# A change to a kernel

A Trainium2 kernel in Tile for eight cores. Each change is traced through the code before it is run; then its result is given, and at the end why.

## The inputs

From the reference program:

~~~python
kernel_name = 'mk_prb_d1_jaxref_r8_150ec5'
~~~

The reference program's inputs, by name, type and shape, before any split over the cores:

~~~text
L0_attn_X: bfloat16 [32, 256, 128]
L0_attn_Wq: bfloat16 [128, 128]
L0_attn_Wk: bfloat16 [128, 128]
L0_attn_Wv: bfloat16 [128, 128]
L0_attn_Wo: bfloat16 [128, 128]
L0_attn_We: bfloat16 [16, 128]
L0_ffn_gate_w: bfloat16 [8, 128]
L0_ffn_w1: bfloat16 [512, 8, 128]
L0_ffn_b1: bfloat16 [8, 512]
L0_ffn_w2: bfloat16 [128, 8, 512]
L0_ffn_b2: bfloat16 [8, 128]
~~~

## The kernel

This version passes the check below.

~~~python
import concourse.bass as bass
import concourse.tile as tile
from concourse import mybir
BF = mybir.dt.bfloat16
F32 = mybir.dt.float32
ALU = mybir.AluOpType
ACT = mybir.ActivationFunctionType
AX = mybir.AxisListType
NB, S, D, H, DK, DE = 4, 256, 128, 16, 8, 16
NT = NB * S // 128
E, F = 8, 512
SCALE = 1.0 / (DK ** 0.5)
def input_shard_spec():
    return {"L0_attn_X": (("core_a", "core_b", "hbm"), None, None)}
def kernel(tc, ins, outs):
    nc = tc.nc
    out = outs[0]
    X = ins["L0_attn_X"]
    with (
        tc.sbuf_pool(name="const", bufs=1) as cp,
        tc.sbuf_pool(name="work", bufs=3) as wp,
        tc.sbuf_pool(name="probs", bufs=4) as pp,
        tc.psum_pool(name="ps_s", bufs=2) as ps_s,
        tc.psum_pool(name="ps_o", bufs=1) as ps_o,
        tc.psum_pool(name="ps_m", bufs=2) as ps_m,
    ):
        x_sb = cp.tile([128, NT, D], BF, name="x_sb")
        Xv = X[:, :, :].rearrange("b (t p) d -> p (b t) d", p=128)
        nc.sync.dma_start(out=x_sb[:, 0:4, :], in_=Xv[:, 0:4, :])
        nc.scalar.dma_start(out=x_sb[:, 4:8, :], in_=Xv[:, 4:8, :])
        wnat = cp.tile([128, 4, D], BF, name="wnat")
        nc.sync.dma_start(out=wnat[:, 0, :], in_=ins["L0_attn_Wq"][:, :])
        nc.scalar.dma_start(out=wnat[:, 1, :], in_=ins["L0_attn_Wk"][:, :])
        wegn = cp.tile([24, D], BF, name="wegn")
        nc.sync.dma_start(out=wegn[0:16, :], in_=ins["L0_attn_We"][:, :])
        nc.sync.dma_start(out=wegn[16:24, :], in_=ins["L0_ffn_gate_w"][:, :])
        nc.scalar.dma_start(out=wnat[:, 2, :], in_=ins["L0_attn_Wv"][:, :])
        nc.sync.dma_start(out=wnat[:, 3, :], in_=ins["L0_attn_Wo"][:, :])
        b1n = cp.tile([E, F], BF, name="b1n")
        nc.sync.dma_start(out=b1n[:], in_=ins["L0_ffn_b1"][:, :])
        b2n = cp.tile([E, D], BF, name="b2n")
        nc.sync.dma_start(out=b2n[:], in_=ins["L0_ffn_b2"][:, :])
        w1n = cp.tile([128, 4, E, D], BF, name="w1n")
        nc.sync.dma_start(out=w1n[:], in_=ins["L0_ffn_w1"][:, :, :].rearrange("(c p) e d -> p c e d", p=128))
        w2n = cp.tile([128, E, F], BF, name="w2n")
        nc.sync.dma_start(out=w2n[:], in_=ins["L0_ffn_w2"][:, :, :])
        ident = cp.tile([128, 128], BF, name="ident")
        nc.gpsimd.memset(ident[:], 1.0)
        nc.gpsimd.affine_select(out=ident[:], in_=ident[:], pattern=[[-1, 128]], compare_op=ALU.is_equal,
                                fill=0.0, base=0, channel_multiplier=1)
        aq = cp.tile([128, H, 32], BF, name="aq")
        ak = cp.tile([128, H, 32], BF, name="ak")
        nc.gpsimd.memset(aq[:], 0.0)
        nc.gpsimd.memset(ak[:], 0.0)
        vaug = cp.tile([128, NT, H, DK + 1], BF, name="vaug")
        nc.gpsimd.memset(vaug[:, :, :, DK:DK + 1], 1.0)
        epsb = cp.tile([128, 1], F32, name="epsb")
        nc.gpsimd.memset(epsb[:], 1e-5)
        iota8 = cp.tile([128, E], F32, name="iota8")
        nc.gpsimd.iota(iota8[:], pattern=[[1, E]], base=0, channel_multiplier=0, allow_small_or_imprecise_dtypes=True)
        st = cp.tile([128, NT, 6], F32, name="st")
        mv = cp.tile([128, NT, 2], F32, name="mv")
        rstd = cp.tile([128, NT], F32, name="rstd")
        xn = cp.tile([128, NT, D], BF, name="xn")
        xnT = cp.tile([128, NT, 128], BF, name="xnT")
        for hf in range(2):
            ts = range(hf * 4, hf * 4 + 4)
            sl = slice(hf * 4, hf * 4 + 4)
            for t in ts:
                nc.vector.bn_stats(out=st[:, t, :], in_=x_sb[:, t, :])
                nc.vector.bn_aggr(out=mv[:, t, :], in_=st[:, t, :])
            nc.scalar.activation(out=rstd[:, sl], in_=mv[:, sl, 1], func=ACT.Sqrt, bias=epsb[:])
            nc.vector.reciprocal(out=rstd[:, sl], in_=rstd[:, sl])
            for t in ts:
                nc.vector.tensor_scalar(out=xn[:, t, :], in0=x_sb[:, t, :], scalar1=mv[:, t, 0:1],
                                        scalar2=rstd[:, t:t + 1], op0=ALU.subtract, op1=ALU.mult)
            tp = ps_m.tile([128, 4, 128], BF, name="tp")
            for i, t in enumerate(ts):
                nc.tensor.transpose(tp[:, i, :], xn[:, t, :], ident[:])
            nc.vector.tensor_copy(out=xnT[:, sl, :], in_=tp[:])
        wvT = cp.tile([128, D], BF, name="wvT")
        woT = cp.tile([128, D], BF, name="woT")
        gT = cp.tile([128, E], BF, name="gT")
        tw = ps_m.tile([128, 5, 128], BF, name="tw", tag="tp")
        nc.tensor.transpose(tw[:, 0, :], wnat[:, 0, :], ident[:])
        nc.tensor.transpose(tw[:, 1, :], wnat[:, 1, :], ident[:])
        nc.tensor.transpose(tw[:, 2, :], wnat[:, 2, :], ident[:])
        nc.tensor.transpose(tw[:, 3, :], wnat[:, 3, :], ident[:])
        nc.tensor.transpose(tw[:, 4, 0:24], wegn[:], ident[0:24, 0:24])
        nc.vector.tensor_copy(out=aq[:, :, 0:DK], in_=tw[:, 0, :].rearrange("p (h r) -> p h r", h=H))
        nc.vector.tensor_copy(out=ak[:, :, 0:DK], in_=tw[:, 1, :].rearrange("p (h r) -> p h r", h=H))
        nc.vector.tensor_scalar(out=aq[:, :, DK:DK + DE], in0=tw[:, 4:5, 0:DE].to_broadcast([128, H, DE]),
                                scalar1=0.1 / SCALE, scalar2=None, op0=ALU.mult)
        nc.vector.tensor_copy(out=ak[:, :, DK:DK + DE], in_=tw[:, 4:5, 0:DE].to_broadcast([128, H, DE]))
        nc.vector.tensor_copy(out=wvT[:], in_=tw[:, 2, :])
        nc.vector.tensor_copy(out=woT[:], in_=tw[:, 3, :])
        nc.vector.tensor_copy(out=gT[:], in_=tw[:, 4, DE:DE + E])
        lg_ps = ps_m.tile([128, NT, E], F32, name="lg_ps", tag="tp")
        for t in range(NT):
            nc.tensor.matmul(lg_ps[:, t, :], lhsT=xnT[:, t, :], rhs=gT[:], start=True, stop=True)
        lg = cp.tile([128, NT, E], F32, name="lg")
        nc.vector.tensor_copy(out=lg[:], in_=lg_ps[:])
        mx = cp.tile([128, NT, 8], F32, name="mx")
        mi = cp.tile([128, NT, 8], mybir.dt.uint32, name="mi")
        for t in range(NT):
            nc.vector.max(out=mx[:, t, :], in_=lg[:, t, :])
            nc.vector.max_index(out=mi[:, t, :], in_max=mx[:, t, :], in_values=lg[:, t, :])
        mif = cp.tile([128, NT, 2], F32, name="mif")
        nc.vector.tensor_copy(out=mif[:], in_=mi[:, :, 0:2])
        ex = cp.tile([128, NT, E], F32, name="ex")
        nc.vector.tensor_tensor(out=ex[:], in0=mx[:], in1=mx[:, :, 0:1].to_broadcast([128, NT, E]), op=ALU.subtract)
        nc.scalar.activation(out=ex[:], in_=ex[:], func=ACT.Exp)
        pr = cp.tile([128, NT, 2], F32, name="pr")
        sm = cp.tile([128, NT], F32, name="sm")
        nc.vector.tensor_reduce(out=sm[:], in_=ex[:], axis=AX.X, op=ALU.add)
        nc.vector.reciprocal(out=sm[:], in_=sm[:])
        nc.vector.tensor_tensor(out=pr[:], in0=ex[:, :, 0:2], in1=sm[:].unsqueeze(2).to_broadcast([128, NT, 2]), op=ALU.mult)
        oh1 = cp.tile([128, NT, E], F32, name="oh1")
        oh2 = cp.tile([128, NT, E], F32, name="oh2")
        io = iota8[:].unsqueeze(1).to_broadcast([128, NT, E])
        nc.vector.tensor_tensor(out=oh1[:], in0=io, in1=mif[:, :, 0:1].to_broadcast([128, NT, E]), op=ALU.is_equal)
        nc.vector.tensor_tensor(out=oh2[:], in0=io, in1=mif[:, :, 1:2].to_broadcast([128, NT, E]), op=ALU.is_equal)
        nc.vector.tensor_tensor(out=oh1[:], in0=oh1[:], in1=pr[:, :, 0:1].to_broadcast([128, NT, E]), op=ALU.mult)
        nc.vector.tensor_tensor(out=oh2[:], in0=oh2[:], in1=pr[:, :, 1:2].to_broadcast([128, NT, E]), op=ALU.mult)
        gate = cp.tile([128, NT, E], F32, name="gate")
        nc.vector.tensor_tensor(out=gate[:], in0=oh1[:], in1=oh2[:], op=ALU.add)
        gateb = cp.tile([128, NT, E], BF, name="gateb")
        nc.vector.tensor_copy(out=gateb[:], in_=gate[:])
        gateT = cp.tile([E, NT, 128], BF, name="gateT")
        gt_ps = ps_m.tile([E, NT, 128], BF, name="gt_ps", tag="tp")
        for t in range(NT):
            nc.tensor.transpose(gt_ps[:, t, :], gateb[:, t, :], ident[:])
        nc.vector.tensor_copy(out=gateT[:], in_=gt_ps[:])
        for hf in range(2):
            vp = ps_m.tile([128, 4, D], F32, name="vp", tag="tp")
            for i in range(4):
                nc.tensor.matmul(vp[:, i, :], lhsT=xnT[:, hf * 4 + i, :], rhs=wvT[:], start=True, stop=True)
            nc.vector.tensor_copy(out=vaug[:, hf * 4:hf * 4 + 4, :, 0:DK],
                                  in_=vp[:].rearrange("p t (h r) -> p t h r", h=H))
        acc = cp.tile([128, NT, D], F32, name="acc")
        qk = cp.tile([128, NB, 4, 2, S], BF, name="qk")
        for b in range(NB):
            av = ps_o.tile([128, 2, H, DK + 1], F32, name="av")
            for g in range(4):
                qp = ps_m.tile([128, 2, S], F32, name="qp", tag="tp")
                rhs = xnT[:, 2 * b:2 * b + 2, :].rearrange("p t q -> p (t q)")
                nc.tensor.matmul(qp[:, 0, :], lhsT=aq[:, 4 * g:4 * g + 4, :].rearrange("p h r -> p (h r)"), rhs=rhs, start=True, stop=True)
                nc.tensor.matmul(qp[:, 1, :], lhsT=ak[:, 4 * g:4 * g + 4, :].rearrange("p h r -> p (h r)"), rhs=rhs, start=True, stop=True)
                nc.vector.tensor_copy(out=qk[:, b, g, :, :], in_=qp[:])
                for jp in range(2):
                    sp = ps_s.tile([128, 2, 2, S], F32, name="sp")
                    for kt in range(2):
                        for jj in range(2):
                            j = jp * 2 + jj
                            nc.tensor.matmul(sp[:, jj, kt, :], lhsT=qk[32 * j:32 * j + 32, b, g, 1, kt * 128:kt * 128 + 128],
                                             rhs=qk[32 * j:32 * j + 32, b, g, 0, :], start=True, stop=True)
                    pt = pp.tile([128, 2, 2, S], BF, name="pt")
                    nc.scalar.activation(out=pt[:], in_=sp[:], func=ACT.Exp, scale=SCALE)
                    for jj in range(2):
                        h = 4 * g + jp * 2 + jj
                        for qt in range(2):
                            for kt in range(2):
                                nc.tensor.matmul(av[:, qt, h, :], lhsT=pt[:, jj, kt, qt * 128:qt * 128 + 128],
                                                 rhs=vaug[:, 2 * b + kt, h, :], start=(kt == 0), stop=(kt == 1))
            rc = wp.tile([128, 2, H], F32, name="rc")
            nc.vector.reciprocal(out=rc[:], in_=av[:, :, :, DK])
            on = wp.tile([128, 2, H, DK], BF, name="on")
            nc.vector.tensor_tensor(out=on[:], in0=av[:, :, :, 0:DK], in1=rc[:].unsqueeze(3).to_broadcast([128, 2, H, DK]), op=ALU.mult)
            ot_ps = ps_m.tile([128, 2, 128], BF, name="ot_ps", tag="tp")
            for qt in range(2):
                nc.tensor.transpose(ot_ps[:, qt, :], on[:, qt, :, :].rearrange("p h r -> p (h r)"), ident[:])
            ot = wp.tile([128, 2, 128], BF, name="ot")
            nc.vector.tensor_copy(out=ot[:], in_=ot_ps[:])
            fin = ps_m.tile([128, 2, D], F32, name="fin", tag="tp")
            for qt in range(2):
                nc.tensor.matmul(fin[:, qt, :], lhsT=ot[:, qt, :], rhs=woT[:], start=True, stop=False)
                nc.tensor.matmul(fin[:, qt, :], lhsT=gateT[:, 2 * b + qt, :], rhs=b2n[:], start=False, stop=True)
            nc.vector.tensor_tensor(out=acc[:, 2 * b:2 * b + 2, :], in0=fin[:], in1=x_sb[:, 2 * b:2 * b + 2, :], op=ALU.add)
        b1T = cp.tile([128, 4, E], F32, name="b1T")
        b1p = ps_m.tile([128, 4, E], BF, name="b1p", tag="tp")
        for c in range(4):
            nc.tensor.transpose(b1p[:, c, :], b1n[:, c * 128:c * 128 + 128], ident[0:E, 0:E])
        nc.vector.tensor_copy(out=b1T[:], in_=b1p[:])
        w1T = cp.tile([128, E, F], BF, name="w1T")
        w2T = cp.tile([128, E, 4, D], BF, name="w2T")
        for e in range(E):
            t1 = ps_m.tile([128, 2, 4, 128], BF, name="t1", tag="tp")
            for c in range(4):
                nc.tensor.transpose(t1[:, 0, c, :], w1n[:, c, e, :], ident[:])
                nc.tensor.transpose(t1[:, 1, c, :], w2n[:, e, c * 128:c * 128 + 128], ident[:])
            nc.vector.tensor_copy(out=w1T[:, e, :], in_=t1[:, 0, :, :].rearrange("p c f -> p (c f)"))
            nc.vector.tensor_copy(out=w2T[:, e, :, :], in_=t1[:, 1, :, :])
        for e in range(E):
            hT = wp.tile([128, 4, NT, 128], BF, name="hT", bufs=2)
            for c in range(4):
                hp = ps_s.tile([128, NT, 128], F32, name="hp", tag="sp")
                for hf in range(2):
                    nc.tensor.matmul(hp[:, hf * 4:hf * 4 + 4, :].rearrange("p t q -> p (t q)"), lhsT=w1T[:, e, c * 128:c * 128 + 128],
                                     rhs=xnT[:, hf * 4:hf * 4 + 4, :].rearrange("p t q -> p (t q)"), start=True, stop=True)
                nc.scalar.activation(out=hT[:, c, :, :], in_=hp[:], func=ACT.Gelu_apprx_tanh, bias=b1T[:, c, e:e + 1])
            for t in range(NT):
                yp = ps_m.tile([128, D], F32, name="yp", tag="tp")
                for c in range(4):
                    nc.tensor.matmul(yp[:], lhsT=hT[:, c, t, :], rhs=w2T[:, e, c, :], start=(c == 0), stop=(c == 3))
                nc.vector.scalar_tensor_tensor(out=acc[:, t, :], in0=yp[:], scalar=gate[:, t, e:e + 1], in1=acc[:, t, :],
                                               op0=ALU.mult, op1=ALU.add)
        ob = cp.tile([128, NT, D], BF, name="ob")
        nc.vector.tensor_copy(out=ob[:], in_=acc[:])
        every = cp.tile([128, 8, NT * D], BF, name="every")
        with tc.collective(replica_groups=[list(range(8))], shared_outs=[every[:]], sems=1) as cc:
            (recv,) = cc.sems
            cc.remote_dma_broadcast_einops(every[:], ob[:].rearrange("p t d -> p (t d)"), remote_sem=recv, repeat="R p f -> S p R f")
            cc.wait_inc(recv, 16, acquire=[every[:]])
        for r in range(8):
            eng = nc.sync if r % 2 == 0 else nc.scalar
            eng.dma_start(out=out[4 * r:4 * r + 4, :, :].rearrange("b (t p) d -> p (b t) d", p=128),
                          in_=every[:, r, :].rearrange("p (t d) -> p t d", d=D))
~~~

## The check

Each version is built for the chip and then run in the instruction-level simulator with its race detector on. The run must end, and the outputs must be finite and agree with the reference within bounds. A version can fail by a data race, a semaphore race, a deadlock, NaN or inf, wrong values, a read of memory that it has not written, or a refusal by the build. The simulator fills memory that was never written with NaN and refuses most reads of bytes that still belong to an earlier tile. Tile gives a tile its slot at its first write; tiles of one tag take their slots in the order in which the code first writes them, while other ready work may be reordered; a deadlock over slots is found when the kernel is built. The race detector takes semaphore waits and drains, with what follows from them, as order. Queue order serves between TensorE's matmuls and transposes, except in the row-tile case below; on another engine it does not order a compute instruction's write after an earlier compute instruction's read, whatever the distance. It also counts as data races, when nothing orders them, two engines on one PSUM bank and 32-partition quadrant, reads included; two matmuls from different row tiles of one tiling mode into one bank and quadrant; and two Pool instructions in which different Q7 cores both read or both write the same 16 partitions, the cores being counted from each operand's start partition. A wait on an engine's compute instruction covers its earlier compute instructions. Most reads of SBUF or PSUM bytes last written under another tensor's name are refused, padding included.

## Change 1, to the kernel above

~~~diff
--- before.py
+++ after.py
@@ -1,152 +1,144 @@
 import concourse.bass as bass
 import concourse.tile as tile
 from concourse import mybir
+from concourse.libnrt import ArmIdentity
+from concourse.kernels.custom_comms.operand import get_peer_info
 BF = mybir.dt.bfloat16
 F32 = mybir.dt.float32
+I32 = mybir.dt.int32
+U32 = mybir.dt.uint32
 ALU = mybir.AluOpType
 ACT = mybir.ActivationFunctionType
 AX = mybir.AxisListType
+ENG = mybir.EngineType
 NB, S, D, H, DK, DE = 4, 256, 128, 16, 8, 16
 NT = NB * S // 128
 E, F = 8, 512
 SCALE = 1.0 / (DK ** 0.5)
+HT = NT // 2
+BLK = 32
+NSC = 10
+NBK = NSC * 128 // BLK
+EW = 2 * F
 def input_shard_spec():
-    return {"L0_attn_X": (("core_a", "core_b", "hbm"), None, None)}
+    ax = ("core_a", "core_b", "hbm")
+    return {"L0_attn_X": (ax, None, None), "L0_ffn_w1": (None, ax, None),
+            "L0_ffn_w2": (None, ax, None), "L0_ffn_b1": (ax, None)}
 def kernel(tc, ins, outs):
     nc = tc.nc
     out = outs[0]
     X = ins["L0_attn_X"]
+    phys = {ArmIdentity(i, n=128).logical: ArmIdentity(i, n=128).pa for i in range(128)}
     with (
         tc.sbuf_pool(name="const", bufs=1) as cp,
         tc.sbuf_pool(name="work", bufs=3) as wp,
-        tc.sbuf_pool(name="probs", bufs=4) as pp,
+        tc.sbuf_pool(name="probs", bufs=5) as pp,
+        tc.tile_pool(name="dram", bufs=1, space=bass.MemoryType.DRAM) as dp,
         tc.psum_pool(name="ps_s", bufs=2) as ps_s,
         tc.psum_pool(name="ps_o", bufs=1) as ps_o,
-        tc.psum_pool(name="ps_m", bufs=2) as ps_m,
+        tc.psum_pool(name="ps_m", bufs=3) as ps_m,
     ):
-        x_sb = cp.tile([128, NT, D], BF, name="x_sb")
-        Xv = X[:, :, :].rearrange("b (t p) d -> p (b t) d", p=128)
-        nc.sync.dma_start(out=x_sb[:, 0:4, :], in_=Xv[:, 0:4, :])
-        nc.scalar.dma_start(out=x_sb[:, 4:8, :], in_=Xv[:, 4:8, :])
-        wnat = cp.tile([128, 4, D], BF, name="wnat")
-        nc.sync.dma_start(out=wnat[:, 0, :], in_=ins["L0_attn_Wq"][:, :])
-        nc.scalar.dma_start(out=wnat[:, 1, :], in_=ins["L0_attn_Wk"][:, :])
-        wegn = cp.tile([24, D], BF, name="wegn")
-        nc.sync.dma_start(out=wegn[0:16, :], in_=ins["L0_attn_We"][:, :])
-        nc.sync.dma_start(out=wegn[16:24, :], in_=ins["L0_ffn_gate_w"][:, :])
-        nc.scalar.dma_start(out=wnat[:, 2, :], in_=ins["L0_attn_Wv"][:, :])
-        nc.sync.dma_start(out=wnat[:, 3, :], in_=ins["L0_attn_Wo"][:, :])
-        b1n = cp.tile([E, F], BF, name="b1n")
-        nc.sync.dma_start(out=b1n[:], in_=ins["L0_ffn_b1"][:, :])
-        b2n = cp.tile([E, D], BF, name="b2n")
-        nc.sync.dma_start(out=b2n[:], in_=ins["L0_ffn_b2"][:, :])
-        w1n = cp.tile([128, 4, E, D], BF, name="w1n")
-        nc.sync.dma_start(out=w1n[:], in_=ins["L0_ffn_w1"][:, :, :].rearrange("(c p) e d -> p c e d", p=128))
-        w2n = cp.tile([128, E, F], BF, name="w2n")
-        nc.sync.dma_start(out=w2n[:], in_=ins["L0_ffn_w2"][:, :, :])
-        ident = cp.tile([128, 128], BF, name="ident")
-        nc.gpsimd.memset(ident[:], 1.0)
-        nc.gpsimd.affine_select(out=ident[:], in_=ident[:], pattern=[[-1, 128]], compare_op=ALU.is_equal,
-                                fill=0.0, base=0, channel_multiplier=1)
-        aq = cp.tile([128, H, 32], BF, name="aq")
-        ak = cp.tile([128, H, 32], BF, name="ak")
-        nc.gpsimd.memset(aq[:], 0.0)
-        nc.gpsimd.memset(ak[:], 0.0)
-        vaug = cp.tile([128, NT, H, DK + 1], BF, name="vaug")
-        nc.gpsimd.memset(vaug[:, :, :, DK:DK + 1], 1.0)
-        epsb = cp.tile([128, 1], F32, name="epsb")
-        nc.gpsimd.memset(epsb[:], 1e-5)
-        iota8 = cp.tile([128, E], F32, name="iota8")
-        nc.gpsimd.iota(iota8[:], pattern=[[1, E]], base=0, channel_multiplier=0, allow_small_or_imprecise_dtypes=True)
-        st = cp.tile([128, NT, 6], F32, name="st")
-        mv = cp.tile([128, NT, 2], F32, name="mv")
-        rstd = cp.tile([128, NT], F32, name="rstd")
-        xn = cp.tile([128, NT, D], BF, name="xn")
-        xnT = cp.tile([128, NT, 128], BF, name="xnT")
-        for hf in range(2):
-            ts = range(hf * 4, hf * 4 + 4)
-            sl = slice(hf * 4, hf * 4 + 4)
-            for t in ts:
-                nc.vector.bn_stats(out=st[:, t, :], in_=x_sb[:, t, :])
-                nc.vector.bn_aggr(out=mv[:, t, :], in_=st[:, t, :])
-            nc.scalar.activation(out=rstd[:, sl], in_=mv[:, sl, 1], func=ACT.Sqrt, bias=epsb[:])
-            nc.vector.reciprocal(out=rstd[:, sl], in_=rstd[:, sl])
-            for t in ts:
-                nc.vector.tensor_scalar(out=xn[:, t, :], in0=x_sb[:, t, :], scalar1=mv[:, t, 0:1],
-                                        scalar2=rstd[:, t:t + 1], op0=ALU.subtract, op1=ALU.mult)
-            tp = ps_m.tile([128, 4, 128], BF, name="tp")
-            for i, t in enumerate(ts):
-                nc.tensor.transpose(tp[:, i, :], xn[:, t, :], ident[:])
-            nc.vector.tensor_copy(out=xnT[:, sl, :], in_=tp[:])
-        wvT = cp.tile([128, D], BF, name="wvT")
-        woT = cp.tile([128, D], BF, name="woT")
-        gT = cp.tile([128, E], BF, name="gT")
-        tw = ps_m.tile([128, 5, 128], BF, name="tw", tag="tp")
-        nc.tensor.transpose(tw[:, 0, :], wnat[:, 0, :], ident[:])
-        nc.tensor.transpose(tw[:, 1, :], wnat[:, 1, :], ident[:])
-        nc.tensor.transpose(tw[:, 2, :], wnat[:, 2, :], ident[:])
-        nc.tensor.transpose(tw[:, 3, :], wnat[:, 3, :], ident[:])
-        nc.tensor.transpose(tw[:, 4, 0:24], wegn[:], ident[0:24, 0:24])
-        nc.vector.tensor_copy(out=aq[:, :, 0:DK], in_=tw[:, 0, :].rearrange("p (h r) -> p h r", h=H))
-        nc.vector.tensor_copy(out=ak[:, :, 0:DK], in_=tw[:, 1, :].rearrange("p (h r) -> p h r", h=H))
-        nc.vector.tensor_scalar(out=aq[:, :, DK:DK + DE], in0=tw[:, 4:5, 0:DE].to_broadcast([128, H, DE]),
-                                scalar1=0.1 / SCALE, scalar2=None, op0=ALU.mult)
-        nc.vector.tensor_copy(out=ak[:, :, DK:DK + DE], in_=tw[:, 4:5, 0:DE].to_broadcast([128, H, DE]))
-        nc.vector.tensor_copy(out=wvT[:], in_=tw[:, 2, :])
-        nc.vector.tensor_copy(out=woT[:], in_=tw[:, 3, :])
-        nc.vector.tensor_copy(out=gT[:], in_=tw[:, 4, DE:DE + E])
-        lg_ps = ps_m.tile([128, NT, E], F32, name="lg_ps", tag="tp")
-        for t in range(NT):
-            nc.tensor.matmul(lg_ps[:, t, :], lhsT=xnT[:, t, :], rhs=gT[:], start=True, stop=True)
-        lg = cp.tile([128, NT, E], F32, name="lg")
-        nc.vector.tensor_copy(out=lg[:], in_=lg_ps[:])
-        mx = cp.tile([128, NT, 8], F32, name="mx")
-        mi = cp.tile([128, NT, 8], mybir.dt.uint32, name="mi")
-        for t in range(NT):
-            nc.vector.max(out=mx[:, t, :], in_=lg[:, t, :])
-            nc.vector.max_index(out=mi[:, t, :], in_max=mx[:, t, :], in_values=lg[:, t, :])
-        mif = cp.tile([128, NT, 2], F32, name="mif")
-        nc.vector.tensor_copy(out=mif[:], in_=mi[:, :, 0:2])
-        ex = cp.tile([128, NT, E], F32, name="ex")
-        nc.vector.tensor_tensor(out=ex[:], in0=mx[:], in1=mx[:, :, 0:1].to_broadcast([128, NT, E]), op=ALU.subtract)
-        nc.scalar.activation(out=ex[:], in_=ex[:], func=ACT.Exp)
-        pr = cp.tile([128, NT, 2], F32, name="pr")
-        sm = cp.tile([128, NT], F32, name="sm")
-        nc.vector.tensor_reduce(out=sm[:], in_=ex[:], axis=AX.X, op=ALU.add)
-        nc.vector.reciprocal(out=sm[:], in_=sm[:])
-        nc.vector.tensor_tensor(out=pr[:], in0=ex[:, :, 0:2], in1=sm[:].unsqueeze(2).to_broadcast([128, NT, 2]), op=ALU.mult)
-        oh1 = cp.tile([128, NT, E], F32, name="oh1")
-        oh2 = cp.tile([128, NT, E], F32, name="oh2")
-        io = iota8[:].unsqueeze(1).to_broadcast([128, NT, E])
-        nc.vector.tensor_tensor(out=oh1[:], in0=io, in1=mif[:, :, 0:1].to_broadcast([128, NT, E]), op=ALU.is_equal)
-        nc.vector.tensor_tensor(out=oh2[:], in0=io, in1=mif[:, :, 1:2].to_broadcast([128, NT, E]), op=ALU.is_equal)
-        nc.vector.tensor_tensor(out=oh1[:], in0=oh1[:], in1=pr[:, :, 0:1].to_broadcast([128, NT, E]), op=ALU.mult)
-        nc.vector.tensor_tensor(out=oh2[:], in0=oh2[:], in1=pr[:, :, 1:2].to_broadcast([128, NT, E]), op=ALU.mult)
-        gate = cp.tile([128, NT, E], F32, name="gate")
-        nc.vector.tensor_tensor(out=gate[:], in0=oh1[:], in1=oh2[:], op=ALU.add)
-        gateb = cp.tile([128, NT, E], BF, name="gateb")
-        nc.vector.tensor_copy(out=gateb[:], in_=gate[:])
-        gateT = cp.tile([E, NT, 128], BF, name="gateT")
-        gt_ps = ps_m.tile([E, NT, 128], BF, name="gt_ps", tag="tp")
-        for t in range(NT):
-            nc.tensor.transpose(gt_ps[:, t, :], gateb[:, t, :], ident[:])
-        nc.vector.tensor_copy(out=gateT[:], in_=gt_ps[:])
-        for hf in range(2):
-            vp = ps_m.tile([128, 4, D], F32, name="vp", tag="tp")
-            for i in range(4):
-                nc.tensor.matmul(vp[:, i, :], lhsT=xnT[:, hf * 4 + i, :], rhs=wvT[:], start=True, stop=True)
-            nc.vector.tensor_copy(out=vaug[:, hf * 4:hf * 4 + 4, :, 0:DK],
-                                  in_=vp[:].rearrange("p t (h r) -> p t h r", h=H))
-        acc = cp.tile([128, NT, D], F32, name="acc")
-        qk = cp.tile([128, NB, 4, 2, S], BF, name="qk")
-        for b in range(NB):
-            av = ps_o.tile([128, 2, H, DK + 1], F32, name="av")
-            for g in range(4):
+        wall = cp.tile([128, E, EW], BF, name="wall")
+        every = cp.tile([128, 8, NB, 2 * D], BF, name="every")
+        wallf = wall[:].rearrange("p e f -> p (e f)")
+        with (
+            tc.collective(replica_groups=[list(range(8))], shared_outs=[wall[:], every[:]], sems=3) as cc,
+        ):
+          with tc.manual_schedule(engines={ENG.Activation}):
+            x_sb = cp.tile([128, NT, D], BF, name="x_sb")
+            Xv = X[:, :, :].rearrange("b (p t) d -> p b (t d)", t=2)
+            xb = x_sb[:].rearrange("p (b t) d -> p b (t d)", t=2)
+            nc.sync.dma_start(out=xb[:, 0:2, :], in_=Xv[:, 0:2, :])
+            nc.scalar.dma_start(out=xb[:, 2:4, :], in_=Xv[:, 2:4, :])
+            wnat = cp.tile([128, 4, D], BF, name="wnat")
+            wegn = cp.tile([24, D], BF, name="wegn")
+            nc.sync.dma_start(out=wnat[:, 0, :], in_=ins["L0_attn_Wq"][:, :])
+            nc.scalar.dma_start(out=wnat[:, 1, :], in_=ins["L0_attn_Wk"][:, :])
+            nc.sync.dma_start(out=wegn[0:16, :], in_=ins["L0_attn_We"][:, :])
+            nc.scalar.dma_start(out=wegn[16:24, :], in_=ins["L0_ffn_gate_w"][:, :])
+            w1n = cp.tile([128, 4, D], BF, name="w1n")
+            nc.sync.dma_start(out=w1n[:], in_=ins["L0_ffn_w1"][:, :, :].rearrange("(c p) e d -> p (c e) d", p=128))
+            w2n = cp.tile([128, F], BF, name="w2n")
+            nc.scalar.dma_start(out=w2n[:], in_=ins["L0_ffn_w2"][:, :, :].rearrange("d e f -> d (e f)"))
+            mine = cp.tile([128, EW], BF, name="mine")
+            nc.sync.dma_start(out=mine[127:128, 0:F], in_=ins["L0_ffn_b1"][:, :])
+            nc.sync.dma_start(out=wnat[:, 2, :], in_=ins["L0_attn_Wv"][:, :])
+            nc.sync.dma_start(out=wnat[:, 3, :], in_=ins["L0_attn_Wo"][:, :])
+            b2n = cp.tile([E, D], BF, name="b2n")
+            nc.sync.dma_start(out=b2n[:], in_=ins["L0_ffn_b2"][:, :])
+            epsb = cp.tile([128, 1], F32, name="epsb")
+            nc.vector.memset(epsb[:], 1e-5)
+            ident = cp.tile([128, 128], BF, name="ident")
+            nc.gpsimd.memset(ident[:], 1.0)
+            nc.gpsimd.affine_select(out=ident[:], in_=ident[:], pattern=[[-1, 128]], compare_op=ALU.is_equal,
+                                    fill=0.0, base=0, channel_multiplier=1)
+            aq = cp.tile([128, H, 32], BF, name="aq")
+            ak = cp.tile([128, H, 32], BF, name="ak")
+            nc.vector.memset(aq[:], 0.0)
+            nc.vector.memset(ak[:], 0.0)
+            vaug = cp.tile([128, NT, H, DK + 1], BF, name="vaug")
+            nc.gpsimd.memset(vaug[:, :, :, DK:DK + 1], 1.0)
+            iota8 = cp.tile([128, E], F32, name="iota8")
+            nc.gpsimd.iota(iota8[:], pattern=[[1, E]], base=0, channel_multiplier=0, allow_small_or_imprecise_dtypes=True)
+            iob = cp.tile([128, NBK], F32, name="iob")
+            nc.gpsimd.iota(iob[:], pattern=[[BLK, NBK]], base=0, channel_multiplier=0, allow_small_or_imprecise_dtypes=True)
+            ones = cp.tile([128, 128], BF, name="ones")
+            nc.gpsimd.memset(ones[:], 1.0)
+            su = cp.tile([128, 128], BF, name="su")
+            nc.gpsimd.affine_select(out=su[:], in_=ones[:], pattern=[[1, 128]], compare_op=ALU.is_gt,
+                                    fill=0.0, base=0, channel_multiplier=-1)
+            tri = cp.tile([128, E, E], F32, name="tri")
+            nc.gpsimd.memset(tri[:], float(BLK))
+            nc.gpsimd.affine_select(out=tri[:], in_=tri[:], pattern=[[1, E], [-1, E]], compare_op=ALU.is_gt,
+                                    fill=0.0, base=0, channel_multiplier=0)
+            zt = cp.tile([128, NSC * D], BF, name="zt")
+            nc.gpsimd.memset(zt[:], 0.0)
+            Xs = [dp.tile([128 * NSC, D], BF, name=f"Xs{h}") for h in range(2)]
+            Ys = [dp.tile([128 * NSC, D], BF, name=f"Ys{h}") for h in range(2)]
+            for h in range(2):
+                nc.gpsimd.dma_start(out=Xs[h][:, :].rearrange("(p s) d -> p (s d)", p=128), in_=zt[:])
+            st = cp.tile([128, NT, 6], F32, name="st")
+            mv = cp.tile([128, NT, 2], F32, name="mv")
+            rstd = cp.tile([128, NT], F32, name="rstd")
+            xn = cp.tile([128, NT, D], BF, name="xn")
+            xnT = cp.tile([128, NT, 128], BF, name="xnT")
+            for hf in range(2):
+                ts = range(hf * 4, hf * 4 + 4)
+                sl = slice(hf * 4, hf * 4 + 4)
+                for t in ts:
+                    nc.vector.bn_stats(out=st[:, t, :], in_=x_sb[:, t, :])
+                    nc.vector.bn_aggr(out=mv[:, t, :], in_=st[:, t, :])
+                nc.scalar.activation(out=rstd[:, sl], in_=mv[:, sl, 1], func=ACT.Sqrt, bias=epsb[:])
+                nc.vector.reciprocal(out=rstd[:, sl], in_=rstd[:, sl])
+                for t in ts:
+                    nc.vector.tensor_scalar(out=xn[:, t, :], in0=x_sb[:, t, :], scalar1=mv[:, t, 0:1],
+                                            scalar2=rstd[:, t:t + 1], op0=ALU.subtract, op1=ALU.mult)
+                tp = ps_m.tile([128, 4, 128], BF, name="tp")
+                for i, t in enumerate(ts):
+                    nc.tensor.transpose(tp[:, i, :], xn[:, t, :], ident[:])
+                nc.vector.tensor_copy(out=xnT[:, sl, :], in_=tp[:])
+            wvT = cp.tile([128, D], BF, name="wvT")
+            woT = cp.tile([128, D], BF, name="woT")
+            gT = cp.tile([128, E], BF, name="gT")
+            tw = ps_m.tile([128, 5, 128], BF, name="tw", tag="tp")
+            nc.tensor.transpose(tw[:, 0, :], wnat[:, 0, :], ident[:])
+            nc.tensor.transpose(tw[:, 1, :], wnat[:, 1, :], ident[:])
+            nc.tensor.transpose(tw[:, 4, 0:24], wegn[:], ident[0:24, 0:24])
+            nc.vector.tensor_copy(out=gT[:], in_=tw[:, 4, DE:DE + E])
+            nc.vector.tensor_copy(out=aq[:, :, 0:DK], in_=tw[:, 0, :].rearrange("p (h r) -> p h r", h=H))
+            nc.vector.tensor_copy(out=ak[:, :, 0:DK], in_=tw[:, 1, :].rearrange("p (h r) -> p h r", h=H))
+            nc.vector.tensor_scalar(out=aq[:, :, DK:DK + DE], in0=tw[:, 4:5, 0:DE].to_broadcast([128, H, DE]),
+                                    scalar1=0.1 / SCALE, scalar2=None, op0=ALU.mult)
+            nc.vector.tensor_copy(out=ak[:, :, DK:DK + DE], in_=tw[:, 4:5, 0:DE].to_broadcast([128, H, DE]))
+            qk = cp.tile([128, NB, 4, 2, S], BF, name="qk")
+            def emit_qk(b, g):
                 qp = ps_m.tile([128, 2, S], F32, name="qp", tag="tp")
                 rhs = xnT[:, 2 * b:2 * b + 2, :].rearrange("p t q -> p (t q)")
                 nc.tensor.matmul(qp[:, 0, :], lhsT=aq[:, 4 * g:4 * g + 4, :].rearrange("p h r -> p (h r)"), rhs=rhs, start=True, stop=True)
                 nc.tensor.matmul(qp[:, 1, :], lhsT=ak[:, 4 * g:4 * g + 4, :].rearrange("p h r -> p (h r)"), rhs=rhs, start=True, stop=True)
                 nc.vector.tensor_copy(out=qk[:, b, g, :, :], in_=qp[:])
+            def emit_s(b, g):
+                pts = []
                 for jp in range(2):
                     sp = ps_s.tile([128, 2, 2, S], F32, name="sp")
                     for kt in range(2):
@@ -156,62 +148,231 @@
                                              rhs=qk[32 * j:32 * j + 32, b, g, 0, :], start=True, stop=True)
                     pt = pp.tile([128, 2, 2, S], BF, name="pt")
                     nc.scalar.activation(out=pt[:], in_=sp[:], func=ACT.Exp, scale=SCALE)
+                    pts.append(pt)
+                return pts
+            avs = {}
+            def emit_av(b, g, pts):
+                if g == 0:
+                    avs[b] = ps_o.tile([128, 2, H, DK + 1], F32, name="av")
+                av = avs[b]
+                for jp in range(2):
                     for jj in range(2):
                         h = 4 * g + jp * 2 + jj
                         for qt in range(2):
                             for kt in range(2):
-                                nc.tensor.matmul(av[:, qt, h, :], lhsT=pt[:, jj, kt, qt * 128:qt * 128 + 128],
+                                nc.tensor.matmul(av[:, qt, h, :], lhsT=pts[jp][:, jj, kt, qt * 128:qt * 128 + 128],
                                                  rhs=vaug[:, 2 * b + kt, h, :], start=(kt == 0), stop=(kt == 1))
-            rc = wp.tile([128, 2, H], F32, name="rc")
-            nc.vector.reciprocal(out=rc[:], in_=av[:, :, :, DK])
-            on = wp.tile([128, 2, H, DK], BF, name="on")
-            nc.vector.tensor_tensor(out=on[:], in0=av[:, :, :, 0:DK], in1=rc[:].unsqueeze(3).to_broadcast([128, 2, H, DK]), op=ALU.mult)
-            ot_ps = ps_m.tile([128, 2, 128], BF, name="ot_ps", tag="tp")
-            for qt in range(2):
-                nc.tensor.transpose(ot_ps[:, qt, :], on[:, qt, :, :].rearrange("p h r -> p (h r)"), ident[:])
-            ot = wp.tile([128, 2, 128], BF, name="ot")
-            nc.vector.tensor_copy(out=ot[:], in_=ot_ps[:])
-            fin = ps_m.tile([128, 2, D], F32, name="fin", tag="tp")
-            for qt in range(2):
-                nc.tensor.matmul(fin[:, qt, :], lhsT=ot[:, qt, :], rhs=woT[:], start=True, stop=False)
-                nc.tensor.matmul(fin[:, qt, :], lhsT=gateT[:, 2 * b + qt, :], rhs=b2n[:], start=False, stop=True)
-            nc.vector.tensor_tensor(out=acc[:, 2 * b:2 * b + 2, :], in0=fin[:], in1=x_sb[:, 2 * b:2 * b + 2, :], op=ALU.add)
-        b1T = cp.tile([128, 4, E], F32, name="b1T")
-        b1p = ps_m.tile([128, 4, E], BF, name="b1p", tag="tp")
-        for c in range(4):
-            nc.tensor.transpose(b1p[:, c, :], b1n[:, c * 128:c * 128 + 128], ident[0:E, 0:E])
-        nc.vector.tensor_copy(out=b1T[:], in_=b1p[:])
-        w1T = cp.tile([128, E, F], BF, name="w1T")
-        w2T = cp.tile([128, E, 4, D], BF, name="w2T")
-        for e in range(E):
-            t1 = ps_m.tile([128, 2, 4, 128], BF, name="t1", tag="tp")
+            acc = cp.tile([128, NT, D], F32, name="acc")
+            rc = cp.tile([128, NB, 2, H], F32, name="rc")
+            def emit_fin(b):
+                av = avs[b]
+                nc.vector.reciprocal(out=rc[:, b, :, :], in_=av[:, :, :, DK])
+                on = wp.tile([128, 2, H, DK], BF, name="on")
+                nc.vector.tensor_tensor(out=on[:], in0=av[:, :, :, 0:DK], in1=rc[:, b, :, :].unsqueeze(3).to_broadcast([128, 2, H, DK]), op=ALU.mult)
+                ot_ps = ps_m.tile([128, 2, 128], BF, name="ot_ps", tag="tp")
+                for qt in range(2):
+                    nc.tensor.transpose(ot_ps[:, qt, :], on[:, qt, :, :].rearrange("p h r -> p (h r)"), ident[:])
+                ot = wp.tile([128, 2, 128], BF, name="ot")
+                nc.vector.tensor_copy(out=ot[:], in_=ot_ps[:])
+                fin = ps_m.tile([128, 2, D], F32, name="fin", tag="tp")
+                for qt in range(2):
+                    nc.tensor.matmul(fin[:, qt, :], lhsT=ot[:, qt, :], rhs=woT[:], start=True, stop=False)
+                    nc.tensor.matmul(fin[:, qt, :], lhsT=gateT[:, 2 * b + qt, :], rhs=b2n[:], start=False, stop=True)
+                nc.vector.tensor_tensor(out=acc[:, 2 * b:2 * b + 2, :], in0=fin[:], in1=x_sb[:, 2 * b:2 * b + 2, :], op=ALU.add)
+            emit_qk(0, 0)
+            lg_ps = ps_m.tile([128, NT, E], F32, name="lg_ps", tag="tp")
+            for t in range(NT):
+                nc.tensor.matmul(lg_ps[:, t, :], lhsT=xnT[:, t, :], rhs=gT[:], start=True, stop=True)
+            lg = cp.tile([128, NT, E], F32, name="lg")
+            nc.vector.tensor_copy(out=lg[:], in_=lg_ps[:])
+            mx = cp.tile([128, NT, 8], F32, name="mx")
+            mi = cp.tile([128, NT, 8], U32, name="mi")
+            for t in range(NT):
+                nc.vector.max(out=mx[:, t, :], in_=lg[:, t, :])
+                nc.vector.max_index(out=mi[:, t, :], in_max=mx[:, t, :], in_values=lg[:, t, :])
+            mif = cp.tile([128, 2, NT], F32, name="mif")
+            nc.vector.tensor_copy(out=mif[:].rearrange("p k t -> p t k"), in_=mi[:, :, 0:2])
+            oh = cp.tile([128, 2, NT, E], BF, name="oh")
+            nc.vector.tensor_tensor(out=oh[:].rearrange("p k t e -> p (k t) e"),
+                                    in0=iota8[:].unsqueeze(1).to_broadcast([128, 2 * NT, E]),
+                                    in1=mif[:].rearrange("p k t -> p (k t)").unsqueeze(2).to_broadcast([128, 2 * NT, E]), op=ALU.is_equal)
+            ms = cp.tile([128, 2, HT, E], BF, name="ms")
+            nc.vector.tensor_tensor(out=ms[:].rearrange("p h t e -> p (h t) e"), in0=oh[:, 0, :, :], in1=oh[:, 1, :, :], op=ALU.add)
+            pf = ps_m.tile([128, 2, HT + 1, E], F32, name="pf", tag="tp")
+            nc.tensor.matmul(pf[:, :, 0:HT, :], lhsT=su[:], rhs=ms[:], start=True, stop=False)
+            for tt in range(HT - 1):
+                n = HT - 1 - tt
+                nc.tensor.matmul(pf[:, :, tt + 1:HT, :], lhsT=ones[:], rhs=ms[:, :, tt:tt + 1, :].to_broadcast([128, 2, n, E]),
+                                 start=False, stop=(tt == HT - 2))
+            for tt in range(HT):
+                nc.tensor.matmul(pf[:, :, HT, :], lhsT=ones[:], rhs=ms[:, :, tt, :], start=(tt == 0), stop=(tt == HT - 1))
+            cmp = cp.tile([128, 2, E, 16], F32, name="cmp")
+            for h in range(2):
+                nc.vector.tensor_tensor(out=cmp[:, h, :, :], in0=pf[:, h, HT, :].unsqueeze(2).to_broadcast([128, E, 16]),
+                                        in1=iob[:, 0:16].unsqueeze(1).to_broadcast([128, E, 16]), op=ALU.is_gt)
+            nblk = cp.tile([128, 2, E], F32, name="nblk")
+            nc.vector.tensor_reduce(out=nblk[:], in_=cmp[:], axis=AX.X, op=ALU.add)
+            trm = cp.tile([128, 2, E, E], F32, name="trm")
+            for h in range(2):
+                nc.vector.tensor_tensor(out=trm[:, h, :, :], in0=tri[:], in1=nblk[:, h, :].unsqueeze(1).to_broadcast([128, E, E]), op=ALU.mult)
+            b32 = cp.tile([128, 2, E], F32, name="b32")
+            nc.vector.tensor_reduce(out=b32[:], in_=trm[:], axis=AX.X, op=ALU.add)
+            q = cp.tile([128, 2, HT, E], F32, name="q")
+            nc.vector.tensor_tensor(out=q[:], in0=pf[:, :, 0:HT, :], in1=b32[:].unsqueeze(2).to_broadcast([128, 2, HT, E]), op=ALU.add)
+            qm = cp.tile([128, 2, NT, E], F32, name="qm")
+            for k in range(2):
+                nc.vector.tensor_tensor(out=qm[:, k, :, :], in0=oh[:, k, :, :], in1=q[:].rearrange("p h t e -> p (h t) e"), op=ALU.mult)
+            posi = cp.tile([128, 2, NT], I32, name="posi")
+            with nc.allow_low_precision("slot numbers are small integers, exact in every format used"):
+                nc.vector.tensor_reduce(out=posi[:], in_=qm[:], axis=AX.X, op=ALU.add)
+            lo = cp.tile([128, 2, NT], I32, name="lo")
+            nc.vector.tensor_scalar(out=lo[:], in0=posi[:], scalar1=127, scalar2=None, op0=ALU.bitwise_and)
+            hi = cp.tile([128, 2, NT], I32, name="hi")
+            nc.vector.tensor_scalar(out=hi[:], in0=posi[:], scalar1=7, scalar2=None, op0=ALU.logical_shift_right)
+            idx = cp.tile([128, 2, NT], U32, name="idx")
+            nc.vector.scalar_tensor_tensor(out=idx[:], in0=lo[:], scalar=float(NSC), in1=hi[:], op0=ALU.mult, op1=ALU.add)
+            nc.vector.memset(xn[:, :, D - 1:D], 1.0)
+            xs = [cp.tile([128, NSC, D], BF, name=f"xs{h}") for h in range(2)]
+            for h in range(2):
+                scs = []
+                for t in range(h * HT, h * HT + HT):
+                    for k in range(2):
+                        i = nc.gpsimd.indirect_dma_start(out=Xs[h][:, :], out_offset=bass.IndirectOffsetOnAxis(ap=idx[:, k, t:t + 1], axis=0),
+                                                         in_=xn[:, t, :], in_offset=None)
+                        for p in scs:
+                            tc.declare_no_dep(i.ins, p.ins, reason="slots of different assignments are different rows")
+                        scs.append(i)
+                nc.sync.dma_start(out=xs[h][:].rearrange("p s d -> p (s d)"), in_=Xs[h][:, :].rearrange("(p s) d -> p (s d)", p=128))
+            ebc = cp.tile([1, 2, NBK, E - 1], F32, name="ebc")
+            for h in range(2):
+                nc.vector.tensor_tensor(out=ebc[:, h, :, :], in0=b32[0:1, h, 1:E].unsqueeze(1).to_broadcast([1, NBK, E - 1]),
+                                        in1=iob[0:1, :].unsqueeze(2).to_broadcast([1, NBK, E - 1]), op=ALU.is_le)
+            ebf = cp.tile([1, 2, NBK], F32, name="ebf")
+            nc.vector.tensor_reduce(out=ebf[:], in_=ebc[:], axis=AX.X, op=ALU.add)
+            eb = cp.tile([1, 2, NBK], I32, name="eb")
+            nc.vector.tensor_scalar(out=eb[:], in0=ebf[:], scalar1=float(EW), scalar2=None, op0=ALU.mult)
+            w1d = cp.tile([128, 4, D], BF, name="w1d")
+            nc.gpsimd.tensor_tensor(out=w1d[:], in0=w1n[:], in1=w1n[:, :, D - 1:D].to_broadcast([128, 4, D]), op=ALU.subtract)
+            t1 = ps_m.tile([128, EW], BF, name="t1", tag="tp")
             for c in range(4):
-                nc.tensor.transpose(t1[:, 0, c, :], w1n[:, c, e, :], ident[:])
-                nc.tensor.transpose(t1[:, 1, c, :], w2n[:, e, c * 128:c * 128 + 128], ident[:])
-            nc.vector.tensor_copy(out=w1T[:, e, :], in_=t1[:, 0, :, :].rearrange("p c f -> p (c f)"))
-            nc.vector.tensor_copy(out=w2T[:, e, :, :], in_=t1[:, 1, :, :])
-        for e in range(E):
-            hT = wp.tile([128, 4, NT, 128], BF, name="hT", bufs=2)
+                nc.tensor.transpose(t1[:, c * 128:c * 128 + 128], w1d[:, c, :], ident[:])
             for c in range(4):
-                hp = ps_s.tile([128, NT, 128], F32, name="hp", tag="sp")
-                for hf in range(2):
-                    nc.tensor.matmul(hp[:, hf * 4:hf * 4 + 4, :].rearrange("p t q -> p (t q)"), lhsT=w1T[:, e, c * 128:c * 128 + 128],
-                                     rhs=xnT[:, hf * 4:hf * 4 + 4, :].rearrange("p t q -> p (t q)"), start=True, stop=True)
-                nc.scalar.activation(out=hT[:, c, :, :], in_=hp[:], func=ACT.Gelu_apprx_tanh, bias=b1T[:, c, e:e + 1])
+                nc.tensor.transpose(t1[:, F + c * 128:F + c * 128 + 128], w2n[:, c * 128:c * 128 + 128], ident[:])
+            nc.scalar.copy(out=mine[0:127, 0:F], in_=t1[0:127, 0:F])
+            nc.scalar.copy(out=mine[:, F:EW], in_=t1[:, F:EW])
+            cc.remote_dma_broadcast_einops(wall[:], mine[:], remote_sem=cc.sems[0], repeat="R p f -> S p R f")
+            cc.wait_inc(cc.sems[0], 16, acquire=[wall[:]])
+            pend = []
+            def pair(n):
+                b, g = divmod(n, 4)
+                if n + 1 < 16:
+                    emit_qk(*divmod(n + 1, 4))
+                pend.append((b, g, emit_s(b, g)))
+                if len(pend) > 1:
+                    pb, pg, pts = pend.pop(0)
+                    emit_av(pb, pg, pts)
+                    if pg == 3:
+                        emit_fin(pb)
+            def emit_v(hf):
+                vp = ps_m.tile([128, 4, D], F32, name="vp", tag="tp")
+                for i in range(4):
+                    nc.tensor.matmul(vp[:, i, :], lhsT=xnT[:, hf * 4 + i, :], rhs=wvT[:], start=True, stop=True)
+                nc.vector.tensor_copy(out=vaug[:, hf * 4:hf * 4 + 4, :, 0:DK],
+                                      in_=vp[:].rearrange("p t (h r) -> p t h r", h=H))
+            pair(0)
+            tw2 = ps_m.tile([128, 2, 128], BF, name="tw2", tag="tp")
+            nc.tensor.transpose(tw2[:, 0, :], wnat[:, 2, :], ident[:])
+            nc.tensor.transpose(tw2[:, 1, :], wnat[:, 3, :], ident[:])
+            nc.vector.tensor_copy(out=wvT[:], in_=tw2[:, 0, :])
+            nc.vector.tensor_copy(out=woT[:], in_=tw2[:, 1, :])
+            emit_v(0)
+            ex = cp.tile([128, NT, E], F32, name="ex")
+            nc.vector.tensor_tensor(out=ex[:], in0=mx[:], in1=mx[:, :, 0:1].to_broadcast([128, NT, E]), op=ALU.subtract)
+            nc.scalar.activation(out=ex[:], in_=ex[:], func=ACT.Exp)
+            pair(1)
+            emit_v(1)
+            pr = cp.tile([128, 2, NT], F32, name="pr")
+            sm = cp.tile([128, NT], F32, name="sm")
+            nc.vector.tensor_reduce(out=sm[:], in_=ex[:], axis=AX.X, op=ALU.add)
+            nc.vector.reciprocal(out=sm[:], in_=sm[:])
+            nc.vector.tensor_tensor(out=pr[:], in0=ex[:, :, 0:2].rearrange("p t k -> p k t"),
+                                    in1=sm[:].unsqueeze(1).to_broadcast([128, 2, NT]), op=ALU.mult)
+            gm = cp.tile([128, 2, NT, E], F32, name="gm")
+            nc.vector.tensor_tensor(out=gm[:].rearrange("p k t e -> p (k t) e"), in0=oh[:].rearrange("p k t e -> p (k t) e"),
+                                    in1=pr[:].rearrange("p k t -> p (k t)").unsqueeze(2).to_broadcast([128, 2 * NT, E]), op=ALU.mult)
+            gateb = cp.tile([128, NT, E], BF, name="gateb")
+            nc.vector.tensor_tensor(out=gateb[:], in0=gm[:, 0, :, :], in1=gm[:, 1, :, :], op=ALU.add)
+            gateT = cp.tile([E, NT, 128], BF, name="gateT")
+            gt_ps = ps_m.tile([E, NT, 128], BF, name="gt_ps", tag="tp")
             for t in range(NT):
-                yp = ps_m.tile([128, D], F32, name="yp", tag="tp")
-                for c in range(4):
-                    nc.tensor.matmul(yp[:], lhsT=hT[:, c, t, :], rhs=w2T[:, e, c, :], start=(c == 0), stop=(c == 3))
-                nc.vector.scalar_tensor_tensor(out=acc[:, t, :], in0=yp[:], scalar=gate[:, t, e:e + 1], in1=acc[:, t, :],
+                nc.tensor.transpose(gt_ps[:, t, :], gateb[:, t, :], ident[:])
+            nc.vector.tensor_copy(out=gateT[:], in_=gt_ps[:])
+            for n in range(2, 12):
+                pair(n)
+            xeT = [cp.tile([128, NSC, 128], BF, name=f"xeT{h}") for h in range(2)]
+            ys = [cp.tile([128, NSC, D], BF, name=f"ys{h}") for h in range(2)]
+            G = cp.tile([128, 2, NT, D], BF, name="G")
+            for h in range(2):
+                for s0 in range(0, NSC, 5):
+                    xp = ps_m.tile([128, 5, 128], BF, name="xp", tag="tp")
+                    for i in range(5):
+                        nc.tensor.transpose(xp[:, i, :], xs[h][:, s0 + i, :], ident[:])
+                    nc.vector.tensor_copy(out=xeT[h][:, s0:s0 + 5, :], in_=xp[:])
+                xf = xeT[h][:].rearrange("p s q -> p (s q)")
+                for gq in range(NBK // 8):
+                    _, regs = nc.values_load_multi_w_load_instructions(
+                        eb[0:1, h, gq * 8:gq * 8 + 8], engines=[ENG.PE], min_val=0, max_val=(E - 1) * EW,
+                        skip_runtime_bounds_check_because="a count of at most seven compares times the stride")
+                    hp = ps_s.tile([128, 4, 256], F32, name="hp", tag="sp")
+                    for bi in range(8):
+                        rhs = xf[:, gq * 256 + bi * BLK:gq * 256 + bi * BLK + BLK]
+                        for c in range(4):
+                            nc.tensor.matmul(hp[:, c, bi * BLK:bi * BLK + BLK], lhsT=wallf[:, bass.ds(regs[bi] + c * 128, 128)],
+                                             rhs=rhs, start=True, stop=True)
+                    hT = wp.tile([128, 4, 256], BF, name="hT")
+                    nc.scalar.activation(out=hT[:], in_=hp[:], func=ACT.Gelu_apprx_tanh)
+                    yp = ps_m.tile([128, 256], F32, name="yp", tag="tp")
+                    for bi in range(8):
+                        for c in range(4):
+                            nc.tensor.matmul(yp[:, bi * BLK:bi * BLK + BLK], lhsT=wallf[:, bass.ds(regs[bi] + (F + c * 128), 128)],
+                                             rhs=hT[:, c, bi * BLK:bi * BLK + BLK], start=(c == 0), stop=(c == 3))
+                    yT = wp.tile([128, 256], BF, name="yT")
+                    nc.vector.tensor_copy(out=yT[:], in_=yp[:])
+                    yt = ps_m.tile([128, 2, 128], BF, name="yt", tag="tp")
+                    for i in range(2):
+                        nc.tensor.transpose(yt[:, i, :], yT[:, i * 128:i * 128 + 128], ident[:])
+                    nc.vector.tensor_copy(out=ys[h][:, gq * 2:gq * 2 + 2, :], in_=yt[:])
+                nc.sync.dma_start(out=Ys[h][:, :].rearrange("(p s) d -> p (s d)", p=128), in_=ys[h][:].rearrange("p s d -> p (s d)"))
+                for t in range(h * HT, h * HT + HT):
+                    for k in range(2):
+                        nc.gpsimd.indirect_dma_start(out=G[:, k, t, :], out_offset=None, in_=Ys[h][:, :],
+                                                     in_offset=bass.IndirectOffsetOnAxis(ap=idx[:, k, t:t + 1], axis=0))
+            for n in range(12, 16):
+                pair(n)
+            pb, pg, pts = pend.pop(0)
+            emit_av(pb, pg, pts)
+            emit_fin(pb)
+          ob = cp.tile([128, NB, 2 * D], BF, name="ob")
+          ov = out[:, :, :].rearrange("(r b) (p t) d -> p r b (t d)", r=8, t=2)
+          for h in range(2):
+            for t in range(h * HT, h * HT + HT):
+                nc.vector.scalar_tensor_tensor(out=acc[:, t, :], in0=G[:, 0, t, :], scalar=pr[:, 0, t:t + 1], in1=acc[:, t, :],
                                                op0=ALU.mult, op1=ALU.add)
-        ob = cp.tile([128, NT, D], BF, name="ob")
-        nc.vector.tensor_copy(out=ob[:], in_=acc[:])
-        every = cp.tile([128, 8, NT * D], BF, name="every")
-        with tc.collective(replica_groups=[list(range(8))], shared_outs=[every[:]], sems=1) as cc:
-            (recv,) = cc.sems
-            cc.remote_dma_broadcast_einops(every[:], ob[:].rearrange("p t d -> p (t d)"), remote_sem=recv, repeat="R p f -> S p R f")
-            cc.wait_inc(recv, 16, acquire=[every[:]])
-        for r in range(8):
-            eng = nc.sync if r % 2 == 0 else nc.scalar
-            eng.dma_start(out=out[4 * r:4 * r + 4, :, :].rearrange("b (t p) d -> p (b t) d", p=128),
-                          in_=every[:, r, :].rearrange("p (t d) -> p t d", d=D))
+                nc.vector.scalar_tensor_tensor(out=ob[:, t // 2, (t % 2) * D:(t % 2) * D + D], in0=G[:, 1, t, :],
+                                               scalar=pr[:, 1, t:t + 1], in1=acc[:, t, :], op0=ALU.mult, op1=ALU.add)
+            bs = slice(2 * h, 2 * h + 2)
+            for arm in tc.SwitchCoreId([ENG.Pool], n=128):
+                rank = arm.logical % 8
+                if rank:
+                    peer = get_peer_info(arm.pa, phys[arm.logical - rank])
+                    cc.remote_dma(every[:, rank, bs, :], ob[:, bs, :], remote_sem=cc.sems[1 + h], pid=peer.peer_pid,
+                                  routing_id=peer.peer_routing_id, dma_engine_mask=peer.peer_dma_mask)
+                else:
+                    n = 0
+                    for r in range(1, 8):
+                        n += bin(get_peer_info(phys[arm.logical + r], arm.pa).peer_dma_mask).count("1")
+                    cc.wait_inc(cc.sems[1 + h], n, acquire=[every[:, 1:8, bs, :]])
+            nc.sync.dma_start(out=ov[:, 0, bs, :], in_=ob[:, bs, :])
+            for b in range(2 * h, 2 * h + 2):
+                eng = nc.sync if b % 2 else nc.scalar
+                eng.dma_start(out=ov[:, 1:8, b, :], in_=every[:, 1:8, b, :])
~~~

### Trace

1. Hunks in order.
 - Header and constants: `BLK=32`, `NSC=10`, `NBK=40`, `EW=1024`. `w1`, `w2` and `b1` are now sharded by expert.
 - Pools: `pp` goes to 5 buffers, `ps_m` to 3, and a DRAM pool is new.
 - One collective with `sems=3` shares `wall` and `every`; the Activation engine has a manual schedule.
 - Loads use `(p t)`, and `mine`, `su`, `tri`, `iob`, `Xs` and `Ys` are new.
 - Attention is split into `emit_qk`, `emit_s`, `emit_av` and `emit_fin`.
 - Routing is by prefix sums in `pf`, then `idx`, then scatters into `Xs`.
 - Expert weights are transposed and broadcast into `wall`.
 - The FFN runs over blocks with register offsets, then `Ys` and a gather into `G`.
 - The output is gathered at rank 0 through `every`.

2. PSUM space. `sp` is 2·2·256·4 = 4096 bytes, two banks, and two buffers give 4 banks. `hp` under tag `sp` is 4·256·4 = 4096 bytes. `av` is 2·16·9·4 = 1152 bytes, 1 bank. `ps_m` takes 3 banks; its largest tiles include `qp` (2048) and `t1` (1024·2 = 2048). The total is exactly 8 banks. In SBUF, `wall` 16 KiB, `every` 16 KiB, `qk` 16 KiB, `pt` 10 KiB and the rest are far below the limit.

3. Token order. `x_sb` holds token 2p+t at partition p, tile t. Queries and keys of a batch share this order, softmax sums over all keys, and `ov` uses the same `(p t)` split on the way out. The order closes.

4. Bias folding. Can column 127 of `xn` be replaced by 1? The normalised row sums to about zero, so w·x equals the sum over d<127 of (w_d − w_127)·x_d. `w1d` forms that difference, rows 0 to 126 of `t1` go to `mine[0:127, 0:F]`, and row 127 comes from the `b1` DMA. All of `mine` is written, since `mine[:, F:EW]` is copied as well. The `memset` of the column follows the transposes that make `xnT`, and Tile tracks that write after read. The bf16 rounding is slightly larger but small.

5. Prefix sums. `su` keeps j−p > 0, so the first matmul gives counts over lower partitions. For tt=0 `ones` adds tile 0 to columns 1 to 3, for tt=1 tile 1 to columns 2 and 3, for tt=2 tile 2 to column 3. The total group at column `HT` starts with `start=True` in the same bank. The Trainium skill's PSUM page says that this clears the bits of the whole bank and not the data; the first group has already ended at tt=2, so nothing of it is lost.

6. Slots. A half has 512 tokens and 1024 assignments. An expert gets at most 512, and `iob[:, 0:16]` is 0 to 480, so at most 16 blocks are counted. Padding adds at most 8·31 = 248, and 1272 ≤ 1280. `tri` sums the blocks before e, times 32. `idx = (pos & 127)*10 + (pos >> 7)`, so row p·10+s loads as `xs[p, s]`, and its transpose puts it at column 128s+p = pos. Rows stay within 0 to 1279 and no two assignments share one.

7. Scatter dependencies. Does `tc.declare_no_dep(i.ins, p.ins, ...)` permit a race? The eight scatters of a half touch disjoint rows by step 6, so unordered writes do not overlap. The zero fill is still a dependency of each one, as only scatter pairs are excused. The load of `xs` must wait for all eight; the printed lines excuse no edge between that load and a scatter. How the builder keeps earlier writers in its history is not printed; no fault is shown.

8. Block experts. `ebc` counts the experts 1 to 7 whose `b32` is at most 32j. The count is 0 to 7, times 1024. The last slice starts at 7168+512+384 = 8064 and ends at 8192, the width of `wallf`. Trailing blocks take expert 7 on rows of zeros, so their outputs are finite. Each `gq` loads eight values for PE; the lines do not show a register limit being met.

9. FFN matmuls. `hp[:, c, bi*32:...]` spans within one bank (c is a 1 KiB step), each with start and stop. In `yp` four matmuls over c form one group before the next `bi` starts, so a clear hits only finished groups. Five trips of 256 columns fill `ys` s = 0..9, hence every row of `Ys` is written before a gather. `xeT` is filled by two trips of five.

10. Slots and lifetimes. pair(0) issues qk(1) and s(0); pair(1) issues s(1) then av(0). At most four `pt` tiles are live, with five buffers. pair(4) ends with av(0,3) and `emit_fin(0)`; pair(5) first writes the next `av`. `emit_v(0)` precedes pair(1), `emit_v(1)` precedes batches 2 and 3, and `gateT` is written before pair(4). After pair(11) two `pt` tiles wait through the FFN, which uses none. The Activation order as written meets each producer earlier in the program. No slot cycle appears.

11. Row tiles in `sp`. `sp[:, jj]` is 2048 bytes, one bank per jj, so row tiles 32j and 32(j+1) write separate banks, and reuse of a slot waits for its Exp.

12. Weight broadcast. Every rank sends `mine` to `wall[:, rank]`, and `cc.wait_inc(cc.sems[0], 16, acquire=[wall[:]])` precedes the FFN reads. The semaphore has this one use.

13. Final gather. On rank≠0 the arm sends `ob[:, bs, :]` to rank 0 at `every[:, rank, bs, :]`. On rank 0 it waits on `cc.sems[1 + h]` for the sum of the mask bits of seven senders. Each half has its own semaphore, so one half's increments cannot meet the other's wait; the slices of ranks 1 to 7 are disjoint. The Trainium skill's DMA page says that a semaphore counts the engines of a transfer, with a total of 16 for a local DMA; a remote increment per set mask bit is consistent in kind but not stated there.

14. Reads of `every` on other ranks. `eng.dma_start(out=ov[:, 1:8, b, :], in_=every[:, 1:8, b, :])` runs on all cores, yet only rank 0 has those bytes written. Ranks 1 to 7 copy never-written NaN to their own `out`, and put their own batch in `ov[:, 0]`. Only rank 0 holds the full correct result. If every rank's copy is compared, NaN is certain; if the output is taken from rank 0 alone, it is harmless. The printed lines do not say which copy is read. No arithmetic consumes these bytes, and they belong to no earlier tile.

15. Final combine. `acc` is complete after the last `emit_fin`; `G0*pr0` is added, then `G1*pr1` into `ob`. `pr` has the layout [k, t] in both uses. `ob` of half 1 is written while half 0 is being sent, on other bytes.

16. Weighing. Routing, slot bounds, PSUM groups and buffers close with real numbers. The riskiest new access is the copy of `every` in step 14; on rank 0 `acquire=[every[:, 1:8, bs, :]]` orders it, and on the others it moves unwritten bytes. The gather to one rank is consistent from end to end as a design in which rank 0 carries the result. The forecast is a pass, with NaN in the other ranks' outputs as the main rival.

Verdict before the run: it passes the check (chance of passing: 62 in 100).

### Result

The version read memory that it had not written, or went out of bounds.

~~~text
concourse.bass_interp.WorkerFailure: Worker process crashed during simulation: 2 (exit code 1), 3 (exit code 1), 4 (exit code 1), 5 (exit code 1), 6 (exit code 1), 7 (exit code 1), 8 (exit code 1)
Worker 2 raised RuntimeError: Attempt to read data for sbuf tensor every_115 (id: 7) accessed memory that's uninitialized
(The other workers' errors are in this exception's `raised`, and on stderr.)
~~~

## Trying a fix

Step 14 found it: `every_115` is `every`, the seven crashed workers 2 to 8 are likely ranks 1 to 7, and each runs the read of `every[:, 1:8, b, :]`. Each must receive all eight ranks' slices, rank 0's included, since `ov[:, 0]` took its own `ob`.

~~~diff
--- before.py
+++ after.py
@@ -362,17 +362,9 @@
                                                scalar=pr[:, 1, t:t + 1], in1=acc[:, t, :], op0=ALU.mult, op1=ALU.add)
             bs = slice(2 * h, 2 * h + 2)
-            for arm in tc.SwitchCoreId([ENG.Pool], n=128):
-                rank = arm.logical % 8
-                if rank:
-                    peer = get_peer_info(arm.pa, phys[arm.logical - rank])
-                    cc.remote_dma(every[:, rank, bs, :], ob[:, bs, :], remote_sem=cc.sems[1 + h], pid=peer.peer_pid,
-                                  routing_id=peer.peer_routing_id, dma_engine_mask=peer.peer_dma_mask)
-                else:
-                    n = 0
-                    for r in range(1, 8):
-                        n += bin(get_peer_info(phys[arm.logical + r], arm.pa).peer_dma_mask).count("1")
-                    cc.wait_inc(cc.sems[1 + h], n, acquire=[every[:, 1:8, bs, :]])
-            nc.sync.dma_start(out=ov[:, 0, bs, :], in_=ob[:, bs, :])
+            cc.remote_dma_broadcast_einops(every[:, :, bs, :].rearrange("p r b d -> p r (b d)"),
+                                           ob[:, bs, :].rearrange("p b d -> p (b d)"),
+                                           remote_sem=cc.sems[1 + h], repeat="R p f -> S p R f")
+            cc.wait_inc(cc.sems[1 + h], 16, acquire=[every[:, :, bs, :]])
             for b in range(2 * h, 2 * h + 2):
                 eng = nc.sync if b % 2 else nc.scalar
-                eng.dma_start(out=ov[:, 1:8, b, :], in_=every[:, 1:8, b, :])
+                eng.dma_start(out=ov[:, :, b, :], in_=every[:, :, b, :])
~~~

Each half is pushed by all eight senders, 2 increments each, so 16 on its own semaphore covers every byte the output loads read on every core. The halves occupy disjoint bytes and no buffer grows. The new risk is that the broadcast refuses a sliced shared destination; a race or wrong value hidden by the crash is the other. Both weigh less than the closed read, which also gives every core the full result. Chance of passing: 77 in 100.

The patched version passed the check.

The run confirms that a core may read `every` once all eight ranks write it there; the patched version was not run on a chip. It cures the fault but gives up the gather to rank 0: every core now receives every slice, and the store of its own slice, now read from `every`, waits for the exchange. "Each must receive all eight ranks' slices" is too strong: moving the reads into rank 0's arm is another place to mend.

## Why change 1 failed

The rule that decides is the check's: a plain DMA copy's read of unwritten SBUF memory fails on any core, whichever copy of `out` is compared. Before the change, the broadcast filled `every` on each core, and `cc.wait_inc(recv, 16, acquire=[every[:]])` ordered the reads after it.

On a chip the DMA would copy stale SBUF bytes into the `out` of seven cores. Whether that harms depends on whether those copies are used, which is not printed; not run.

The trace in hindsight. Step 14 had the fault in hand and let it go. It wrote that "if the output is taken from rank 0 alone, it is harmless", as if only a compared output could fail the check. The check as printed fails a version by "a read of memory that it has not written", on its own, so which copy is compared did not matter. Its "NaN is certain" was wrong too: the simulator refused the read before any output was compared. The remark that "No arithmetic consumes these bytes" was equally beside the point, since a DMA source is a read.

Step 16 repeated the error: it called the bytes unwritten, forecast a pass, and named NaN in outputs as the rival in place of the read itself.

Step 13 treats the wait as a wait on rank 0. `cc.wait_inc` executes nothing there; it makes later accesses of the buffers in `acquire=` wait. A read after the join waits for the largest count over the arms, so rank 0 was still covered; on the senders the join pads the count, which orders their read but gives it no writer.

To carry over. When an all-to-all exchange becomes a gather to one rank, check on each rank that the bytes of every later read of the receive buffer are written in that rank's own copy, by itself or by a peer; a plain DMA copy counts as a read, even if its result is discarded.
